# A change to a kernel

A Trainium2 kernel in Tile for eight cores. Each change is traced through the code before it is run; then its result is given, and at the end why.

## The inputs

From the reference program:

~~~python
kernel_name = 'mk_seq_postln_d1_jaxref_r4_9938ad'
~~~

The reference program's inputs, by name, type and shape, before any split over the cores:

~~~text
L0_attn_x: bfloat16 [8, 1024, 256]
L0_attn_w_qkv: bfloat16 [256, 768]
L0_attn_w_out: bfloat16 [256, 256]
L0_ffn_fc1_A: bfloat16 [64, 256, 64]
L0_ffn_fc1_B: bfloat16 [64, 64, 1024]
L0_ffn_fc2_A: bfloat16 [64, 1024, 64]
L0_ffn_fc2_B: bfloat16 [64, 64, 256]
L0_ffn_fc1_logits: bfloat16 [64]
L0_ffn_fc2_logits: bfloat16 [64]
~~~

## The kernel

This version passes the check below.

~~~python
import contextlib
import numpy as np
import ml_dtypes
import concourse.bass as bass
from concourse import mybir
from concourse.libnrt import PhysicalAddress, get_dma_mask_from_physical, logical_to_physical_core_id
F32 = mybir.dt.float32
BF = mybir.dt.bfloat16
U32 = mybir.dt.uint32
ALU = mybir.AluOpType
ACTF = mybir.ActivationFunctionType
AX = mybir.AxisListType
P = 128
NT = 8
D = 256
H = 16
HD = 16
FF = 1024
NR = 8
ALL = ("core_a", "core_b", "hbm")
def input_shard_spec():
    return {
        "L0_attn_x": (ALL, None, None),
        "L0_ffn_fc1_A": (None, "core_a", None),
        "L0_ffn_fc1_B": (None, None, ("core_b", "hbm")),
        "L0_ffn_fc2_A": (None, ALL, None),
    }
C_ID, C_COS, C_SIN, C_IOTA, C_LT, C_RQ, C_I = 0, 128, 256, 384, 512, 576, 577
C_SPLIT = 578
C_CAUSAL, C_BLK = 578, 706
C_END = 842
def _tables():
    scale = float(HD ** (-0.25))
    half = HD // 2
    inv = (1.0 / np.float32(10000.0) ** (np.arange(half, dtype=np.float32) / np.float32(half))).astype(np.float32)
    fr = np.arange(NT * P, dtype=np.float32)[:, None] * inv[None, :]
    cos = np.cos(fr).astype(np.float32) * scale
    sin = np.sin(fr).astype(np.float32) * scale
    bt = np.zeros((P, C_END), np.float32)
    for t in range(NT):
        c, s = cos[t * P:(t + 1) * P], sin[t * P:(t + 1) * P]
        bt[:, C_COS + t * 16:C_COS + t * 16 + 16] = np.concatenate([c, c], 1)
        bt[:, C_SIN + t * 16:C_SIN + t * 16 + 16] = np.concatenate([-s, s], 1)
    bt[:, C_ID:C_ID + P] = np.eye(P)
    j, i = np.meshgrid(np.arange(P), np.arange(P), indexing="ij")
    bt[:, C_CAUSAL:C_CAUSAL + P] = (i >= j)
    for h in range(8):
        bt[h * 16:(h + 1) * 16, C_BLK + h * 17:C_BLK + (h + 1) * 17] = 1.0
    ii = np.arange(P)
    bt[:, C_IOTA:C_IOTA + P] = (ii % 32)[None, :]
    bt[:, C_LT:C_LT + 64] = (np.arange(64)[None, :] < ii[:, None])
    bt[:, C_RQ] = ii // 32
    bt[:, C_I] = ii
    return bt.astype(ml_dtypes.bfloat16)
def send(nc, cc, arm, sem, every, mine, out, t0, n):
    lg = arm.logical
    r = lg % NR
    phys = [logical_to_physical_core_id(lg - r + k, arm.node_id_4, trn_type="TRN2") for k in range(NR)]
    masks = [get_dma_mask_from_physical(p, phys[0]) for p in phys]
    dst = PhysicalAddress.from_phys(phys[0])
    cols = slice(t0 * D, (t0 + n) * D)
    if r:
        cc.remote_dma(every[:, r - 1, cols], mine[:, t0:t0 + n, :].rearrange("p t d -> p (t d)"), remote_sem=sem,
                      pid=dst.pnc, routing_id=dst.rid, dma_engine_mask=masks[r])
    else:
        cc.wait_entry_barrier(synchronizes=[])
        cc.wait_inc(sem, sum(m.bit_count() for m in masks[1:]), acquire=[every[:, :, cols]])
        for t in range(t0, t0 + n):
            nc.sync.dma_start(out=out[1:NR, t * P:(t + 1) * P, :].rearrange("r p d -> p r d"),
                              in_=every[:, :, t * D:(t + 1) * D])
def kernel(tc, ins, outs):
    nc = tc.nc
    x_d, wqkv_d, wout_d = ins["L0_attn_x"], ins["L0_attn_w_qkv"], ins["L0_attn_w_out"]
    a1_d, b1_d = ins["L0_ffn_fc1_A"], ins["L0_ffn_fc1_B"]
    a2_d, b2_d = ins["L0_ffn_fc2_A"], ins["L0_ffn_fc2_B"]
    lg = [ins["L0_ffn_fc1_logits"], ins["L0_ffn_fc2_logits"]]
    out = outs[0]
    bt_d = nc.inline_tensor(_tables(), name="ktab_bf")
    ENG = mybir.EngineType
    CH = [list(range(NR))]
    with (
        tc.sbuf_pool(name="pers", bufs=1) as pp,
        tc.sbuf_pool(name="work", bufs=3) as wp,
        tc.psum_pool(name="ps", bufs=1) as ps,
        contextlib.ExitStack() as es,
    ):
        es.enter_context(tc.manual_schedule(engines={ENG.PE, ENG.Activation, ENG.DVE, ENG.Pool}))
        def S(shape, dt=F32, name="s_ps"):
            return ps.tile(shape, dt, name=name, tag="S", bufs=4)
        def O(shape, dt=F32, name="o_ps"):
            return ps.tile(shape, dt, name=name, tag="O", bufs=3)
        tmp = {}
        lrow = pp.tile([64, 2, 64], BF, name="lrow")
        cst = pp.tile([P, 3], F32, name="cst")
        ones = pp.tile([64, P], F32, name="ones")
        bt = pp.tile([P, C_END], BF, name="bt")
        x_sb = pp.tile([P, NT, D], BF, name="x_sb")
        wqkv = pp.tile([P, 2, 768], BF, name="wqkv")
        wout = pp.tile([P, 2, D], BF, name="wout")
        xv = x_d[0].rearrange("(t p) d -> p t d", p=P)
        nc.sync.dma_start(out=x_sb[:, 0:2], in_=xv[:, 0:2])
        nc.scalar.dma_start(out=bt[:, 0:C_SPLIT], in_=bt_d[:, 0:C_SPLIT])
        nc.sync.dma_start(out=wqkv[:], in_=wqkv_d.rearrange("(a p) n -> p a n", p=P))
        for s in range(2):
            nc.gpsimd.dma_start(out=lrow[:, s, :], in_=lg[s].rearrange("(o k) -> o k", o=1).to_broadcast([64, 64]))
        nc.sync.dma_start(out=x_sb[:, 2:4], in_=xv[:, 2:4])
        nc.scalar.dma_start(out=bt[:, C_SPLIT:C_END], in_=bt_d[:, C_SPLIT:C_END])
        nc.sync.dma_start(out=x_sb[:, 4:8], in_=xv[:, 4:8])
        nc.sync.dma_start(out=wout[:], in_=wout_d.rearrange("(a p) n -> p a n", p=P))
        ident = bt[:, C_ID:C_ID + P]
        causal = bt[:, C_CAUSAL:C_CAUSAL + P]
        every = pp.tile([P, NR - 1, NT * D], BF, name="every")
        vaug = pp.tile([P, NT, H, 17], BF, name="vaug")
        qx = [pp.tile([P, 2, D], BF, name=f"qx{i}") for i in range(3)]
        nc.gpsimd.memset(cst[:, 2:3], -0.5)
        nc.gpsimd.memset(ones[:], 1.0)
        nc.gpsimd.memset(vaug[:, :, :, 16:17], 1.0)
        for q in qx:
            nc.gpsimd.memset(q[:], 0.0)
        xT = pp.tile([P, 2, NT, P], BF, name="xT")
        qT = pp.tile([P, 2, 2, NT, P], BF, name="qT")
        kT = pp.tile([P, 2, NT, P], BF, name="kT")
        ktok = pp.tile([P, NT, D], BF, name="ktok")
        def xtr(t, tag, eng):
            xt_ps = tag([P, 2, P], BF, name="xt_ps")
            for a in range(2):
                nc.tensor.transpose(xt_ps[:, a, :], x_sb[:, t, a * P:(a + 1) * P], ident)
            eng(out=xT[:, :, t, :], in_=xt_ps[:])
        lcol = pp.tile([64, 2], F32, name="lcol")
        nmax = pp.tile([64, 2], F32, name="nmax")
        gt = pp.tile([64, 2], F32, name="gt")
        eq = pp.tile([64, 2], F32, name="eq")
        rank = pp.tile([64, 2], F32, name="rank")
        ee = pp.tile([64, 2, 2], F32, name="ee")
        esel = pp.tile([64, 2], F32, name="esel")
        junk = pp.tile([64, 6, 64], F32, name="junk")
        perm = pp.tile([64, 2, P], F32, name="perm")
        permb = pp.tile([64, 2, P], BF, name="permb")
        idx = [(pp.tile([32, 1], U32, name=f"idxa{s}"), pp.tile([P, 1], U32, name=f"idxb{s}")) for s in range(2)]
        wsel = [pp.tile([P, 1], F32, name=f"w{s}") for s in range(2)]
        def topk_a():
            nc.vector.tensor_copy(out=cst[:, 0:2], in_=bt[:, C_RQ:C_RQ + 2])
            for s in range(2):
                nc.vector.scalar_tensor_tensor(out=junk[:, s], in0=lrow[:, s, :], scalar=1.0, in1=ident[0:64, 0:64],
                                               op0=ALU.mult, op1=ALU.mult, accum_out=lcol[:, s:s + 1])
            nc.vector.tensor_reduce(out=nmax[:], in_=lrow[:], axis=AX.X, op=ALU.max, negate=True)
            for s in range(2):
                nc.vector.tensor_scalar(out=junk[:, 4 + s], in0=lrow[:, s, :], scalar1=lcol[:, s:s + 1], scalar2=None,
                                        op0=ALU.is_gt, op1=ALU.add, accum_out=gt[:, s:s + 1])
                nc.vector.scalar_tensor_tensor(out=junk[:, 2 + s], in0=lrow[:, s, :], scalar=lcol[:, s:s + 1],
                                               in1=bt[0:64, C_LT:C_LT + 64], op0=ALU.is_equal, op1=ALU.mult,
                                               accum_out=eq[:, s:s + 1])
            nc.vector.tensor_tensor(out=rank[:], in0=gt[:], in1=eq[:], op=ALU.add)
            for s in range(2):
                nc.vector.tensor_scalar(out=permb[:, s, :], in0=bt[0:64, C_IOTA:C_IOTA + P], scalar1=rank[:, s:s + 1],
                                        scalar2=None, op0=ALU.is_equal)
                nc.scalar.activation(out=ee[:, s, 1:2], in_=lcol[:, s:s + 1], func=ACTF.Exp, bias=nmax[:, s:s + 1])
        def topk_b():
            pi = O([P, 2], name="pi")
            for s in range(2):
                nc.tensor.matmul(pi[:, s:s + 1], lhsT=permb[:, s, :], rhs=bt[0:64, C_I:C_I + 1], start=True, stop=True)
            for s in range(2):
                nc.vector.tensor_copy(out=idx[s][0][:], in_=pi[0:32, s:s + 1])
                nc.vector.tensor_scalar(out=idx[s][1][:], in0=pi[:, s:s + 1], scalar1=4.0, scalar2=cst[:, 0:1],
                                        op0=ALU.mult, op1=ALU.add)
        def topk_c():
            for s in range(2):
                nc.vector.tensor_copy(out=perm[:, s, :], in_=permb[:, s, :])
                nc.vector.scalar_tensor_tensor(out=esel[:, s:s + 1], in0=rank[:, s:s + 1], scalar=31.5,
                                               in1=ee[:, s, 1:2], op0=ALU.is_lt, op1=ALU.mult)
        def topk_pw():
            pw = O([P, 4], name="pw")
            for s in range(2):
                nc.tensor.matmul(pw[:, 2 * s:2 * s + 1], lhsT=perm[:, s, :], rhs=ee[:, s, 1:2], start=True, stop=True)
                nc.tensor.matmul(pw[:, 2 * s + 1:2 * s + 2], lhsT=ones[:], rhs=esel[:, s:s + 1], start=True, stop=True)
            tmp["pw"] = pw
        def topk_d():
            pw = tmp.pop("pw")
            for s in range(2):
                rs = pp.tile([P, 1], F32, name=f"rs{s}")
                nc.vector.reciprocal(out=rs[:], in_=pw[:, 2 * s + 1:2 * s + 2])
                nc.vector.tensor_tensor(out=wsel[s][:], in0=pw[:, 2 * s:2 * s + 1], in1=rs[:], op=ALU.mult)
        abig, bbig = [], []
        RUN = 8192 - 48
        def gathers():
            for s, (ad, bd) in enumerate(((a1_d, b1_d), (a2_d, b2_d))):
                idxa, idxb = idx[s]
                ab = pp.tile([P, 8192], BF, name=f"ab{s}")
                bb = pp.tile([P, 16, 256], BF, name=f"bb{s}")
                for rq in range(4):
                    nc.gpsimd.indirect_dma_start(
                        out=ab[32 * rq:32 * rq + 32, 0:RUN], out_offset=None,
                        in_=ad.rearrange("k d r -> k (d r)"),
                        in_offset=bass.IndirectOffsetOnAxis(ap=idxa[:, 0:1], axis=0),
                        element_offset=rq * 16)
                nc.gpsimd.indirect_dma_start(
                    out=bb[:].rearrange("p a b -> p (a b)"), out_offset=None,
                    in_=bd.rearrange("k (q r) f -> (k q) (r f)", q=4),
                    in_offset=bass.IndirectOffsetOnAxis(ap=idxb[:, 0:1], axis=0))
                abig.append(ab)
                bbig.append(bb)
        def qkv(t):
            qk_ps = S([P, 512], name="qk_ps")
            v_ps = O([P, 256], name="v_ps")
            for a in range(2):
                nc.tensor.matmul(qk_ps[:], lhsT=xT[:, a, t, :], rhs=wqkv[:, a, 0:512], start=(a == 0), stop=(a == 1))
            for a in range(2):
                nc.tensor.matmul(v_ps[:], lhsT=xT[:, a, t, :], rhs=wqkv[:, a, 512:768], start=(a == 0), stop=(a == 1))
            tmp["qkv", t] = (qk_ps, v_ps)
        def evac_qk(t):
            qk = wp.tile([P, 512], BF, name="qk")
            nc.scalar.copy(out=qk[:], in_=tmp["qkv", t][0][:])
            tmp["qk", t] = qk
        def evac_v(t):
            v_ps = tmp.pop(("qkv", t))[1]
            nc.scalar.copy(out=vaug[:, t, :, 0:16], in_=v_ps[:].rearrange("p (h e) -> p h e", h=H))
        def rope(t, pool_add):
            qk = tmp.pop(("qk", t))
            ta = wp.tile([P, 512], BF, name="ta")
            tb = wp.tile([P, 512], BF, name="tb")
            cosv = bt[:, C_COS + t * 16:C_COS + t * 16 + 16].unsqueeze(1).to_broadcast([P, 32, 16])
            nc.vector.tensor_tensor(out=ta[:].rearrange("p (h e) -> p h e", e=16),
                                    in0=qk[:].rearrange("p (h e) -> p h e", e=16), in1=cosv, op=ALU.mult)
            qk4 = qk[:].rearrange("p (h u e) -> p h u e", u=2, e=8)
            tb4 = tb[:].rearrange("p (h u e) -> p h u e", u=2, e=8)
            for u in range(2):
                sv = bt[:, C_SIN + t * 16 + u * 8:C_SIN + t * 16 + u * 8 + 8].unsqueeze(1).to_broadcast([P, 32, 8])
                nc.vector.tensor_tensor(out=tb4[:, :, u, :], in0=qk4[:, :, 1 - u, :], in1=sv, op=ALU.mult)
            tt = wp.tile([P, 512], BF, name="tt")
            (nc.gpsimd if pool_add else nc.vector).tensor_tensor(out=tt[:], in0=ta[:], in1=tb[:], op=ALU.add)
            tmp["tt", t] = tt
        def expo(t):
            tt = tmp["tt", t]
            te = wp.tile([P, 512], BF, name="te")
            nc.scalar.activation(out=te[:], in_=tt[:], func=ACTF.Exp)
            tmp["te", t] = te
        def elu(t):
            tt, te = tmp.pop(("tt", t)), tmp.pop(("te", t))
            t1 = wp.tile([P, 512], BF, name="t1")
            nc.vector.tensor_scalar(out=t1[:], in0=tt[:], scalar1=1.0, scalar2=None, op0=ALU.add)
            tu = wp.tile([P, 512], BF, name="tu")
            nc.vector.tensor_scalar(out=tu[:], in0=te[:], scalar1=1.0, scalar2=None, op0=ALU.min)
            q = qx[t % 3]
            for o in range(2):
                def ev(ap):
                    return ap.rearrange("p (g o e) -> p g o e", o=2, e=16)[:, :, o, :]
                nc.vector.tensor_tensor(out=ev(q[:, o, :]), in0=ev(t1[:, 0:256]), in1=ev(tu[:, 0:256]), op=ALU.max)
            nc.vector.tensor_tensor(out=ktok[:, t, :], in0=t1[:, 256:512], in1=tu[:, 256:512], op=ALU.max)
        def qktr(t):
            q = qx[t % 3]
            tr = (O if t >= NT - 2 else S)([P, 6, P], BF, name="tr_ps")
            for a in range(2):
                for o in range(2):
                    nc.tensor.transpose(tr[:, a * 2 + o, :], q[:, o, a * P:(a + 1) * P], ident)
                nc.tensor.transpose(tr[:, 4 + a, :], ktok[:, t, a * P:(a + 1) * P], ident)
            tmp["tr", t] = tr
        def trevac_q(t):
            nc.vector.tensor_copy(out=qT[:, :, :, t, :].rearrange("p a o k -> p (a o) k"), in_=tmp["tr", t][:, 0:4, :])
        def trevac_k(t):
            nc.scalar.copy(out=kT[:, :, t, :], in_=tmp.pop(("tr", t))[:, 4:6, :])
        def ok(t):
            return 0 <= t < NT
        def a1_period(t, mid=None):
            if ok(t + 2):
                qkv(t + 2)
            if ok(t + 4):
                xtr(t + 4, O, nc.scalar.copy)
            if ok(t + 2):
                evac_qk(t + 2)
            if ok(t - 3):
                trevac_k(t - 3)
            if ok(t):
                rope(t, t >= 4)
                expo(t)
            if ok(t + 2):
                evac_v(t + 2)
            if ok(t - 1):
                elu(t - 1)
                qktr(t - 1)
            if mid:
                mid()
            if ok(t - 2):
                trevac_q(t - 2)
        x1 = pp.tile([P, NT, D], BF, name="x1")
        eps_nh = cst[:, 2:3]
        def ln_stats(key, src_ps):
            st6 = wp.tile([P, 6], F32, name="st6")
            mv = wp.tile([P, 2], F32, name="mv")
            nc.vector.bn_stats(out=st6[:], in_=src_ps)
            nc.vector.bn_aggr(out=mv[:], in_=st6[:])
            tmp[key] = mv
        def ln_rstd(key, neg):
            mv = tmp[key]
            ve = wp.tile([P, 1], F32, name="ve")
            rstd = wp.tile([P, 1], F32, name="rstd")
            nc.gpsimd.tensor_scalar(out=ve[:], in0=mv[:, 1:2], scalar1=1e-5, scalar2=None, op0=ALU.add)
            nc.gpsimd.tensor_tensor(out=rstd[:], in0=ve[:], in1=eps_nh, op=ALU.pow)
            nmr = None
            if neg:
                nmr = wp.tile([P, 1], F32, name="nmr")
                nc.gpsimd.tensor_scalar(out=nmr[:], in0=mv[:, 0:1], scalar1=rstd[:], scalar2=-1.0, op0=ALU.mult,
                                        op1=ALU.mult)
            tmp[key] = (mv, rstd, nmr)
        def scores(t):
            sc = [S([P, 2, 2, P], name="sc") for _ in range(4)]
            for a in range(2):
                for g in range(4):
                    r = slice(32 * g, 32 * g + 32)
                    nc.tensor.matmul(sc[g][:, a, :, :], lhsT=kT[r, a, t, :], rhs=qT[r, a, :, t, :],
                                     start=(a == 0), stop=(a == 1), skip_group_check=True)
            tmp["sc", t] = sc
        def masks_dve(t, g):
            sc, sT = tmp["sc", t], tmp["sT", t]
            nc.vector.tensor_tensor(
                out=sT[:, g].rearrange("p a o k -> p (a o) k"), in0=sc[g][:].rearrange("p a o k -> p (a o) k"),
                in1=causal.unsqueeze(1).to_broadcast([P, 4, P]), op=ALU.mult)
        def masks_pool(t):
            sc = tmp["sc", t]
            sT = wp.tile([P, 4, 2, 2, P], BF, name="sT")
            for g in (2, 3):
                sr = wp.tile([P, 4, P], BF, name="sr", bufs=6)
                nc.scalar.copy(out=sr[:], in_=sc[g][:].rearrange("p a o k -> p (a o) k"))
                nc.gpsimd.affine_select(out=sT[:, g].rearrange("p a o k -> p (a o) k"), in_=sr[:],
                                        pattern=[[0, 4], [1, P]], compare_op=ALU.is_ge, fill=0.0, base=0,
                                        channel_multiplier=-1)
            tmp["sT", t] = sT
        def state(t):
            if t == 0:
                tmp["st_ps"] = ps.tile([P, 2, 136], F32, name="st_ps", tag="ST", bufs=1)
            for a in range(2):
                nc.tensor.matmul(tmp["st_ps"][:, a, :], lhsT=ktok[:, t, a * P:(a + 1) * P],
                                 rhs=vaug[:, t, a * 8:(a + 1) * 8, :],
                                 start=(t == 0 and a == 0), stop=True, skip_group_check=True)
        def stmask(t):
            st = wp.tile([P, 2, 136], BF, name="st")
            nc.vector.tensor_tensor(out=st[:], in0=tmp["st_ps"][:],
                                    in1=bt[:, C_BLK:C_BLK + 136].unsqueeze(1).to_broadcast([P, 2, 136]), op=ALU.mult)
            tmp["st", t] = st
        def inter(t):
            ot = O([P, 512], name="o_ps")
            tmp["ot", t] = ot
            tmp["o", t] = o_ps = ot[:, 0:272].rearrange("p (h e) -> p h e", e=17)
            if t == 0:
                return
            st = tmp.pop(("st", t))
            for a in range(2):
                for o in range(2):
                    nc.tensor.matmul(ot[:, a * 136:(a + 1) * 136], lhsT=qT[:, a, o, t, :], rhs=st[:, a, :],
                                     start=(a == 0 and o == 0), stop=False, skip_group_check=True)
        def pv(t):
            o_ps = tmp["o", t]
            first = t == 0
            sT = tmp.pop(("sT", t))
            for g in (0, 1, 2, 3):
                for a in range(2):
                    for o in range(2):
                        h = a * 8 + 2 * g + o
                        last = (g == 3 and a == 1 and o == 1)
                        nc.tensor.matmul(o_ps[:, h, :], lhsT=sT[:, g, a, o, :], rhs=vaug[:, t, h, :],
                                         start=first, stop=last, skip_group_check=True)
                        first = False
        def den(t):
            dn = wp.tile([P, H], F32, name="dn")
            nc.vector.tensor_scalar(out=dn[:], in0=tmp["o", t][:, :, 16], scalar1=1e-6, scalar2=None, op0=ALU.max)
            tmp["dn", t] = dn
        def rec(t):
            rc = wp.tile([P, H], F32, name="rc")
            nc.vector.reciprocal(out=rc[:], in_=tmp.pop(("dn", t))[:])
            tmp["rc", t] = rc
        def obm(t):
            o_ps = tmp.pop(("o", t))
            ob = wp.tile([P, D], BF, name="ob")
            nc.vector.tensor_tensor(out=ob[:].rearrange("p (h e) -> p h e", e=16), in0=o_ps[:, :, 0:16],
                                    in1=tmp.pop(("rc", t))[:].unsqueeze(2).to_broadcast([P, H, 16]), op=ALU.mult)
            tmp["ob", t] = ob
        def bnst(key, src_ps):
            st6 = wp.tile([P, 6], F32, name="st6")
            nc.vector.bn_stats(out=st6[:], in_=src_ps)
            tmp[key] = st6
        def bnag(key):
            mv = wp.tile([P, 2], F32, name="mv")
            nc.vector.bn_aggr(out=mv[:], in_=tmp[key][:])
            tmp[key] = mv
        def otr(t):
            ob = tmp.pop(("ob", t))
            ot = tmp["ot", t][:, 288:416].bitcast(BF).rearrange("p (a k) -> p a k", a=2)
            for a in range(2):
                nc.tensor.transpose(ot[:, a, :], ob[:, a * P:(a + 1) * P], ident)
            tmp["ott", t] = ot
        def oTcopy(t):
            oT = wp.tile([P, 2, P], BF, name="oT")
            nc.scalar.copy(out=oT[:], in_=tmp.pop(("ott", t)))
            tmp["oT", t] = oT
        def wo(t):
            oT = tmp.pop(("oT", t))
            y = tmp.pop(("ot", t))[:, 0:256]
            for a in range(2):
                nc.tensor.matmul(y, lhsT=oT[:, a, :], rhs=wout[:, a, :], start=(a == 0), stop=False,
                                 skip_group_check=True)
            for a in range(2):
                nc.tensor.matmul(y[:, a * P:(a + 1) * P], lhsT=xT[:, a, t, :], rhs=ident, start=False,
                                 stop=(a == 1), skip_group_check=True)
            tmp["y", t] = y
        def x1norm(t):
            mv, rstd, nmr = tmp.pop(("mva", t))
            y = tmp.pop(("y", t))
            nc.scalar.activation(out=x1[:, t, :], in_=y, func=ACTF.Identity, bias=nmr[:], scale=rstd[:])
        def a2_period(t, mid=None, dve=None, pe=None):
            if ok(t - 1):
                den(t - 1)
                rec(t - 1)
                obm(t - 1)
                otr(t - 1)
            if ok(t):
                masks_pool(t)
                masks_dve(t, 0)
                masks_dve(t, 1)
                if t < NT - 1:
                    state(t)
                    stmask(t + 1)
            if ok(t - 1):
                oTcopy(t - 1)
            if ok(t + 1):
                scores(t + 1)
            if mid:
                mid()
            if ok(t - 1):
                wo(t - 1)
            if ok(t):
                inter(t)
                pv(t)
            if ok(t - 1):
                bnst(("mva", t - 1), tmp["y", t - 1])
                bnag(("mva", t - 1))
                ln_rstd(("mva", t - 1), True)
            if ok(t - 2):
                x1norm(t - 2)
            if dve:
                dve()
            if pe:
                pe()
        wmine = pp.tile([P, 512], BF, name="wmine")
        wall = pp.tile([P, NR, 512], BF, name="wall")
        asc = [pp.tile([P, P, 16], BF, name=f"asc{s}") for s in range(2)]
        def ascale(s):
            nc.vector.tensor_scalar(out=asc[s][:], in0=abig[s][:].rearrange("p (d r) -> p d r", r=64)[:, :, 0:16],
                                    scalar1=wsel[s][:], scalar2=None, op0=ALU.mult)
        def compose(s, r0, r1):
            w_ps = O([P, 256], name="w_ps")
            for r in range(r0, r1):
                nc.tensor.matmul(w_ps[:], lhsT=asc[s][:, :, r], rhs=bbig[s][:, r, :], start=(r == r0),
                                 stop=(r == r1 - 1))
            if r0 == 0:
                wh = wp.tile([P, 256], F32, name="wh")
                nc.scalar.copy(out=wh[:], in_=w_ps[:])
                tmp["wh"] = wh
            else:
                nc.vector.tensor_tensor(out=wmine[:, s * 256:(s + 1) * 256], in0=w_ps[:], in1=tmp.pop("wh")[:],
                                        op=ALU.add)
        def wgather():
            with tc.collective(replica_groups=CH, shared_outs=[wall[:]], sems=1) as cc:
                (recv,) = cc.sems
                inc = cc.remote_dma_broadcast_einops(wall[:], wmine[:], remote_sem=recv, repeat="R p f -> S p R f")
                cc.wait_inc(recv, inc, acquire=[wall[:]])
        mine = pp.tile([P, NT, D], BF, name="mine")
        def x1tr(t):
            x1t_ps = ps.tile([P, 2, P], BF, name="x1t_ps", tag="ST", bufs=1)
            for a in range(2):
                nc.tensor.transpose(x1t_ps[:, a, :], x1[:, t, a * P:(a + 1) * P], ident)
            x1T = wp.tile([P, 2, P], BF, name="x1T")
            nc.vector.tensor_copy(out=x1T[:], in_=x1t_ps[:])
            tmp["x1T", t] = x1T
        def ffn1(t):
            x1T = tmp["x1T", t]
            hT = wp.tile([P, 8, P], BF, name="hT")
            for hf in range(2):
                h_ps = S([P, 4, P], name="h_ps")
                for j in range(4):
                    ft_i = hf * 4 + j
                    for a in range(2):
                        c0 = (ft_i % 2) * P
                        nc.tensor.matmul(h_ps[:, j, :], lhsT=wall[:, a * 4 + ft_i // 2, c0:c0 + P], rhs=x1T[:, a, :],
                                         start=(j == 0 and a == 0), stop=(a == 1), skip_group_check=True)
                nc.scalar.activation(out=hT[:, hf * 4:(hf + 1) * 4, :], in_=h_ps[:], func=ACTF.Gelu_apprx_tanh)
            tmp["hT", t] = hT
        def ffn2(t):
            x1T, hT = tmp.pop(("x1T", t)), tmp.pop(("hT", t))
            y_ps = O([P, D], name="y2_ps")
            for f in range(8):
                nc.tensor.matmul(y_ps[:], lhsT=hT[:, f, :], rhs=wall[:, f, 256:512], start=(f == 0), stop=(f == 7))
            tmp["y2", t] = y_ps
        def fnorm(t):
            y_ps = tmp.pop(("y2", t))
            yr = wp.tile([P, D], F32, name="yr")
            nc.vector.tensor_tensor(out=yr[:], in0=y_ps[:], in1=x1[:, t, :], op=ALU.add)
            bnst(("mvf", t), yr[:])
            bnag(("mvf", t))
            ln_rstd(("mvf", t), False)
            mv, rstd, _ = tmp.pop(("mvf", t))
            nc.vector.tensor_scalar(out=mine[:, t, :], in0=yr[:], scalar1=mv[:, 0:1], scalar2=rstd[:],
                                    op0=ALU.subtract, op1=ALU.mult)
        PIECES = [(0, 2), (2, 2), (4, 2), (6, 1), (7, 1)]
        def send_piece(cc, i):
            t0, n = PIECES[i]
            nc.sync.dma_start(out=out[0, t0 * P:(t0 + n) * P, :].rearrange("(t p) d -> p t d", p=P),
                              in_=mine[:, t0:t0 + n, :])
            for arm in tc.SwitchCoreId([ENG.Pool, ENG.SP], n=256):
                send(nc, cc, arm, cc.sems[i], every, mine, out, t0, n)
        xtr(0, O, nc.vector.tensor_copy)
        xtr(1, O, nc.scalar.copy)
        topk_a()
        qkv(0)
        evac_qk(0)
        evac_v(0)
        xtr(2, O, nc.scalar.copy)
        topk_b()
        gathers()
        qkv(1)
        evac_qk(1)
        evac_v(1)
        xtr(3, O, nc.scalar.copy)
        for t in range(0, NT):
            mid = {2: topk_c, 3: topk_pw, 4: topk_d}.get(t)
            a1_period(t, mid)
        a2_period(-1)
        a1_period(NT)
        a2_period(0, mid=lambda: a1_period(NT + 1))
        a2_period(1, mid=lambda: a1_period(NT + 2), dve=lambda: ascale(0))
        a2_period(2, pe=lambda: compose(0, 0, 8))
        a2_period(3, pe=lambda: compose(0, 8, 16), dve=lambda: ascale(1))
        a2_period(4, pe=lambda: compose(1, 0, 8))
        a2_period(5, pe=lambda: compose(1, 8, 16))
        wgather()
        a2_period(6)
        a2_period(7)
        cc2 = es.enter_context(tc.collective(replica_groups=CH, shared_outs=[every[:]], sems=len(PIECES)))
        a2_period(8)
        a2_period(9)
        nxt = 0
        for t in range(-2, NT + 2):
            if ok(t + 2):
                x1tr(t + 2)
            if ok(t + 1):
                ffn1(t + 1)
            if ok(t):
                ffn2(t)
            if ok(t - 1):
                fnorm(t - 1)
            if nxt < len(PIECES) and sum(PIECES[nxt]) <= t:
                send_piece(cc2, nxt)
                nxt += 1
~~~

## The check

Each version is built for the chip and then run in the instruction-level simulator with its race detector on. The run must end, and the outputs must be finite and agree with the reference within bounds. A version can fail by a data race, a semaphore race, a deadlock, NaN or inf, wrong values, a read of memory that it has not written, or a refusal by the build. The simulator fills memory that was never written with NaN and refuses most reads of bytes that still belong to an earlier tile. Tile gives a tile its slot at its first write; tiles of one tag take their slots in the order in which the code first writes them, while other ready work may be reordered; a deadlock over slots is found when the kernel is built.

## Change 1, to the kernel above

~~~diff
--- before.py
+++ after.py
@@ -267,7 +267,7 @@
                 xtr(t + 4, O, nc.scalar.copy)
             if ok(t + 2):
                 evac_qk(t + 2)
-            if ok(t - 3):
+            if ok(t - 3) and t < NT:
                 trevac_k(t - 3)
             if ok(t):
                 rope(t, t >= 4)
@@ -281,6 +281,8 @@
                 mid()
             if ok(t - 2):
                 trevac_q(t - 2)
+                if t >= NT - 1:
+                    trevac_k(t - 2)
         x1 = pp.tile([P, NT, D], BF, name="x1")
         eps_nh = cst[:, 2:3]
         def ln_stats(key, src_ps):
@@ -406,39 +408,43 @@
             y = tmp.pop(("y", t))
             nc.scalar.activation(out=x1[:, t, :], in_=y, func=ACTF.Identity, bias=nmr[:], scale=rstd[:])
         def a2_period(t, mid=None, dve=None, pe=None):
+            if ok(t):
+                masks_dve(t, 0)
+            if ok(t - 2):
+                bnst(("mva", t - 2), tmp["y", t - 2])
+            if ok(t):
+                masks_dve(t, 1)
+            if ok(t - 2):
+                bnag(("mva", t - 2))
+                ln_rstd(("mva", t - 2), True)
+            if ok(t) and t < NT - 1:
+                state(t)
+            if ok(t + 1):
+                scores(t + 1)
+            if ok(t - 2):
+                x1norm(t - 2)
+            if ok(t + 1):
+                masks_pool(t + 1)
+            if mid:
+                mid()
             if ok(t - 1):
                 den(t - 1)
                 rec(t - 1)
                 obm(t - 1)
-                otr(t - 1)
-            if ok(t):
-                masks_pool(t)
-                masks_dve(t, 0)
-                masks_dve(t, 1)
-                if t < NT - 1:
-                    state(t)
-                    stmask(t + 1)
-            if ok(t - 1):
-                oTcopy(t - 1)
-            if ok(t + 1):
-                scores(t + 1)
-            if mid:
-                mid()
-            if ok(t - 1):
-                wo(t - 1)
             if ok(t):
                 inter(t)
                 pv(t)
-            if ok(t - 1):
-                bnst(("mva", t - 1), tmp["y", t - 1])
-                bnag(("mva", t - 1))
-                ln_rstd(("mva", t - 1), True)
-            if ok(t - 2):
-                x1norm(t - 2)
+            if ok(t) and t < NT - 1:
+                stmask(t + 1)
             if dve:
                 dve()
+            if ok(t - 1):
+                otr(t - 1)
+                oTcopy(t - 1)
             if pe:
                 pe()
+            if ok(t - 1):
+                wo(t - 1)
         wmine = pp.tile([P, 512], BF, name="wmine")
         wall = pp.tile([P, NR, 512], BF, name="wall")
         asc = [pp.tile([P, P, 16], BF, name=f"asc{s}") for s in range(2)]
@@ -525,7 +531,7 @@
         a2_period(-1)
         a1_period(NT)
         a2_period(0, mid=lambda: a1_period(NT + 1))
-        a2_period(1, mid=lambda: a1_period(NT + 2), dve=lambda: ascale(0))
+        a2_period(1, dve=lambda: ascale(0))
         a2_period(2, pe=lambda: compose(0, 0, 8))
         a2_period(3, pe=lambda: compose(0, 8, 16), dve=lambda: ascale(1))
         a2_period(4, pe=lambda: compose(1, 0, 8))
~~~

### Trace

1. The hunks, in order.
 - `a1_period`, first hunk: the early `trevac_k(t - 3)` is now limited to `t < NT`. It touches kT and the `tr` PSUM tiles (tags S and O).
 - `a1_period`, second hunk: for `t >= NT - 1`, `trevac_k(t - 2)` follows `trevac_q(t - 2)`.
 - `a2_period`: the body is reordered. `masks_pool` moves one period earlier, and stats plus `x1norm` move to the front, with stats one period later. `stmask` goes after `pv`, and `otr`, `oTcopy`, `wo` go to the end, with `pe` between `oTcopy` and `wo`. It touches S (4 banks), O (3), ST (1), sT, sr, st, mv and x1.
 - Driver: `a2_period(1)` loses `mid=lambda: a1_period(NT + 2)`.

2. Is each kT tile still written exactly once?
 - The early form runs at t=3..7 and covers tiles 0..4.
 - The late form runs at t=7, 8, 9 and covers 5, 6, 7.
 - At t=7 both run, on tiles 4 and 5. `tmp.pop(("tr", t))` in `trevac_k` comes after `trevac_q` has read the same key.
 - `a1_period(10)` held only `trevac_k(7)`, which now runs at t=9 as the `mid` of period 0. Nothing else is lost by dropping that call: at t=10, `ok(t - 2)` is false.

3. `trevac_q(5)` on DVE and `trevac_k(5)` on ACT now sit side by side and read one bank; `[P, 6, P]` BF is 1536 bytes. The Trainium skill, on PSUM, says two engines reading one bank and quadrant at once collide. Could they? Both operands are slices of the one tile `tr`, and accesses by two engines to one bank of a tensor are serialized by the framework's bank-level dependencies. No hand semaphore is involved, so no collision arises.

4. Trip t=-1. Only `ok(t + 1)` holds, so `scores(0)` and then `masks_pool(0)` run.
 - `scores(0)` takes all four S banks. The last S tile before it is tr(5), since `O if t >= NT - 2` puts tr(6) and tr(7) in O.
 - tr(5) is read by `trevac_q(5)` and `trevac_k(5)`, both in `a1_period(7)` ahead of this call. With the old placement, `trevac_k(5)` would stand behind the ACT copies of `masks_pool(0)`, which wait for `scores(0)`. The second hunk removes that cycle.
 - kT and qT of tile 0 were written at t=3 and t=2.

5. Trip t=0.
 - `masks_dve(0, 0)` reads `tmp["sT", 0]`, set in trip -1.
 - `state(0)` starts st_ps.
 - `scores(1)` needs S banks: g=2,3 of sc(0) were freed by the ACT copies in trip -1, and g=0,1 by the two DVE masks issued just before.
 - `masks_pool(1)` follows `scores(1)`, so `tmp["sc", 1]` exists.
 - `mid` drains tr(7), written by `qktr(7)` in `a1_period(8)`.
 - `inter(0)` allocates ot(0), `pv(0)` starts its bank with `first`, and `stmask(1)` reads st_ps after `state(0)`.

6. Middle trip t=3, order per engine.
 - PE: `state(3)`, `scores(4)`, `inter(3)`, `pv(3)`, `otr(2)`, compose(0,8,16), `wo(2)`.
 - DVE: mask g0, bn_stats of y(1), mask g1, bn_aggr, den/rec/obm(2), `stmask(4)`, `ascale(1)`, the compose add.
 - ACT: `x1norm(1)`, sr copies of sc(4), `oTcopy(2)`.
 - Pool: rstd(1), affine_select(4).
 - Is there a cycle? Mask g1 waits behind bn_stats(1), which needs `wo(1)`, at the end of PE's period 2. `wo(1)` needs `oTcopy(1)`, which follows sr copies of sc(3), and those follow `scores(3)`, earlier on PE. `state(3)` must wait until `stmask(3)` has read st_ps; that was issued on DVE in period 2. `otr(2)` needs obm(2), which needs `pv(2)` from period 2. Every edge points to an earlier entry.

7. O slots.
 - At `inter(3)`, ot(1) has its last reader `x1norm(1)` ahead in ACT order, ot(2) is live, and the previous w_ps has been copied to `wh`. A slot is free.
 - At compose in period 3, ot(2) and ot(3) are live and the third slot carries w_ps, evacuated by the DVE add.
 - Could slots rotate strictly, so that w_ps falls on ot(2)? The old code had the same inter/compose sequence. There w_ps would have waited for `x1norm(2)`, which sits behind `oTcopy(3)`, and that needs an `otr(3)` queued after compose on PE. Rotation would have stopped the passing kernel, so slots come from whichever are free; three suffice.
 - Before period 5's compose the live ones are ot(4) and ot(5), again two.

8. Accumulation bits in ot. `inter(t)`/`pv(t)` finish in period t. `otr(t)` writes columns 288:416 in period t+1, and `wo(t)` opens with `start=(a == 0)`. The Trainium skill, on PSUM, says a 2-byte transpose clears the bank's bits as a first matmul does; no group in ot(t) is open between `pv(t)` and `wo(t)`. Compose, now between `otr` and `wo`, uses another bank. `wo` overwrites columns 0:256 after obm has read them, through ob, otr, oTcopy and oT. No partial sum is harmed.

9. Values of the running state. `stmask(t+1)` reads sums of tiles 0..t, as `state(t)` precedes it and `state(t+1)` comes one period later. `inter(t+1)` consumes st(t+1). Last: `state(6)`, `stmask(7)`, `inter(7)`. Moving `stmask` after `pv` changes no number.

10. Work-pool rings of 3. sT(t+1) is first written while sT(t) is live: two. At most one st waits between periods. mv, rstd and nmr of `("mva", t-2)` are now made and used inside one period. sr has 6 buffers for two per period. All fit, with no tag enlarged.

11. Stats and last trips.
 - `bnst(("mva", t - 2), tmp["y", t - 2])` finds y written by `wo(t-2)` in period t-1.
 - `x1norm` pops it after `ln_rstd` has made the triple; bn_stats and the ACT read of y's bank are ordered through that chain.
 - Period 8: stats(6), x1norm(6), den/obm(7), `otr(7)`, `wo(7)`. Period 9: stats(7), x1norm(7). All eight x1 tiles precede `x1tr`.
 - st_ps is last read by `stmask(7)`, so the single ST bank is free for x1t_ps.

12. Collective. `wgather()` follows period 5, whose PE compose needs `inter(5)`, which needs x1norm(3), which needs rstd(3), on Pool in period 5 ahead of the collective. rstd(4) now stands after it, but nothing feeding wmine needs rstd(4). The sends come later and are untouched.

13. Operand legality. No call has a new engine or operand; the Pool work still reads sr and mv from SBUF, as the Trainium skill requires of an engine without PSUM access. Weighing: no fault was found. The riskiest new access is the earlier `masks_pool(t + 1)` with its ACT reads of S banks; it is closed by `scores(t + 1)` standing just before it and by `trevac_k(5)` moving into `a1_period(7)`. The forecast is a pass, the residual doubt being a slot cycle.

Verdict before the run: it passes the check (chance of passing: 90 in 100).

### Result

The version passed the check.

## Why change 1 passed

A near version deadlocked:

~~~text
concourse.bass_interp.DeadlockException: Deadlock detected!
Tile sc_515 (needed by I-519, InstMatmult from kernel.py::309) is waiting for a slot of tag 'S' of pool 'ps' (bufs=4); all of that tag's slots are held by sc_512, sc_513, sc_514, tr_ps_479.
If the tiles on a line above must be live at the same time, raise bufs= for their tag or give some of them another tag.
Core 0, ins I-520, InstMatmult from kernel.py::309 deadlocked waiting for instruction I-519, InstMatmult from kernel.py::309 to start in instruction I-520
Core 0, ins I-521, InstMatmult from kernel.py::309 deadlocked waiting for instruction I-520, InstMatmult from kernel.py::309 to start in instruction I-521
[cut]
~~~

From that version to this one:

~~~diff
--- before.py
+++ after.py
@@ -268,5 +268,5 @@
             if ok(t + 2):
                 evac_qk(t + 2)
-            if ok(t - 3):
+            if ok(t - 3) and t < NT:
                 trevac_k(t - 3)
             if ok(t):
@@ -282,4 +282,6 @@
             if ok(t - 2):
                 trevac_q(t - 2)
+                if t >= NT - 1:
+                    trevac_k(t - 2)
         x1 = pp.tile([P, NT, D], BF, name="x1")
         eps_nh = cst[:, 2:3]
@@ -530,5 +532,5 @@
         a1_period(NT)
         a2_period(0, mid=lambda: a1_period(NT + 1))
-        a2_period(1, mid=lambda: a1_period(NT + 2), dve=lambda: ascale(0))
+        a2_period(1, dve=lambda: ascale(0))
         a2_period(2, pe=lambda: compose(0, 0, 8))
         a2_period(3, pe=lambda: compose(0, 8, 16), dve=lambda: ascale(1))
~~~

The weak point is the S tag in trip -1. `scores(0)` needs all four S slots, and `masks_pool(0)` now puts ACT copies of `sc[2]` and `sc[3]` directly behind it. The last earlier S tile is tile 5's `tr_ps`, since `qktr` uses `O if t >= NT - 2`. Its slot returns only after `trevac_k(5)`, also on ACT. The line `if t >= NT - 1:` with `trevac_k(t - 2)` runs that read in `a1_period(7)`, ahead of the ACT copies.

The near version keeps `trevac_k(5)` in `a1_period(8)`, behind them. Its message shows `sc_515` waiting while `sc_512`, `sc_513`, `sc_514` and `tr_ps_479` hold the slots. `sc_515` is likely `sc[3]`, and `tr_ps_479` likely tile 5. PE stops at I-519. The copy of `sc[2]` needs its a=1 matmul, which the a-outer loop issues after that stop, so ACT never reaches `trevac_k(5)`.

The deciding rule comes from the message and the code: a tile's slot must not be freed only by work queued behind something that needs the slot. In the first kernel `masks_pool(0)` stood in `a2_period(0)`, after `a1_period(8)`, which protected the late evacuation. The near deadlock gives no program for a chip; chip behaviour of the passing version was not run.

The trace in hindsight. The forecast was right. Step 4 decided it: it named tr(5) as the last S tile and the cycle through `trevac_k(5)` and the ACT copies, which the near version's deadlock bears out, though the printed part of its message names only the slot holders and PE.

One false detail is in step 12: "inter(5), which needs x1norm(3)". At `inter(5)` the slot of period 4's w_ps is free once copied to `wh`; it is period 5's compose that needs the slot of ot(3), hence x1norm(3). Its conclusion on the collective stands.

Step 7 inferred free-slot allocation from the passing kernel rather than from a printed rule. The pass settles the residual doubt about a slot cycle. The other counts checked agree with the code, including 1536 bytes and tiles 0..4 and 5, 6, 7.

To carry over. When a consumer is moved earlier on an in-order engine, check every full-tag allocation it waits for, and confirm that no read freeing one of the tag's old tiles is queued behind that consumer on the same engine.
